# A change to a kernel

A Trainium2 kernel in Tile for eight cores. Each change is traced through the code before it is run; then its result is given, and at the end why.

## The inputs

From the reference program:

~~~python
kernel_name = 'mk_pixart_seq_d1_seqx_r4_5fe24f'
~~~

The reference program's inputs, by name, type and shape, before any split over the cores:

~~~text
x: bfloat16 [16, 256, 256]
cond_1024: bfloat16 [16, 256]
ctx_1024: bfloat16 [16, 256, 256]
L0_xcond_W_mod: bfloat16 [256, 1536]
L0_xcond_b_mod: bfloat16 [1536]
L0_xcond_W_qkv: bfloat16 [256, 768]
L0_xcond_b_qkv: bfloat16 [768]
L0_xcond_W_proj: bfloat16 [256, 256]
L0_xcond_b_proj: bfloat16 [256]
L0_xcond_W_qc: bfloat16 [256, 256]
L0_xcond_b_qc: bfloat16 [256]
L0_xcond_W_kvc: bfloat16 [256, 512]
L0_xcond_b_kvc: bfloat16 [512]
L0_xcond_W_cproj: bfloat16 [256, 256]
L0_xcond_b_cproj: bfloat16 [256]
L0_xcond_W_mlp1: bfloat16 [256, 1024]
L0_xcond_b_mlp1: bfloat16 [1024]
L0_xcond_W_mlp2: bfloat16 [1024, 256]
L0_xcond_b_mlp2: bfloat16 [256]
~~~

## The kernel

This version passes the check below.

~~~python
from concourse import mybir
from concourse.libnrt import PhysicalAddress
from concourse.masks import make_identity
from concourse.replica_groups import get_dma_mask_from_physical, logical_to_physical_core_id
ACT = mybir.ActivationFunctionType
ALU = mybir.AluOpType
AX = mybir.AxisListType
BF = mybir.dt.bfloat16
F32 = mybir.dt.float32
EPS = 1e-6
SAFE = 65536.0
W8 = ("core_a", "core_b", "hbm")
def input_shard_spec():
    return {
        "x": (W8, None, None),
        "cond_1024": (W8, None),
        "ctx_1024": (W8, None, None),
    }
def kernel(tc, ins, outs):
    nc = tc.nc
    out = outs[0]
    g = lambda n: ins["L0_xcond_" + n]
    with (
        tc.sbuf_pool(name="w", bufs=1) as wp,
        tc.psum_pool(name="ps", bufs=2) as pS,
        tc.psum_pool(name="pv", bufs=1) as pV,
        tc.psum_pool(name="pm", bufs=3) as pM,
    ):
        sb = lambda shape, dt, name: wp.tile(shape, dt, name=name)
        bank = lambda name: pM.tile([128, 2, 256], F32, name=name, tag="M")
        bankb = lambda name: pM.tile([128, 2, 512], BF, name=name, tag="M")
        big = lambda name: pS.tile([128, 2, 2, 256], F32, name=name, tag="S")
        xt = [sb([128, 2, 256], BF, f"x{b}") for b in range(2)]
        ct = [sb([128, 2, 256], BF, f"c{b}") for b in range(2)]
        rowsC = sb([4, 128], BF, "rowsC")
        rowsA = sb([18, 128], BF, "rowsA")
        rowsB = sb([14, 128], BF, "rowsB")
        brow = sb([128, 3, 256], BF, "brow")
        bgate = sb([128, 2, 256], BF, "bgate")
        nc.gpsimd.memset(bgate[:], 0.0)
        nc.gpsimd.memset(brow[:], 0.0)
        wmod = sb([128, 2, 1536], BF, "wmod")
        wqkv = sb([128, 2, 768], BF, "wqkv")
        wproj = sb([128, 2, 256], BF, "wproj")
        wqc = sb([128, 2, 256], BF, "wqc")
        wkvc = sb([128, 2, 512], BF, "wkvc")
        wcproj = sb([128, 2, 256], BF, "wcproj")
        wm1 = sb([128, 2, 1024], BF, "wm1")
        wm2 = sb([128, 8, 256], BF, "wm2")
        kc = lambda w: w.rearrange("(k p) n -> p k n", p=128)
        tok = lambda t, b: t[b].rearrange("(p j) d -> p j d", j=2)
        vec = lambda v: v.rearrange("(c p) -> c p", p=128)
        row = lambda v, lo: v[lo:lo + 256].unsqueeze(0)
        with tc.block(schedule_with_timeline_sim=True):
            nc.sync.dma_start(out=xt[0][:], in_=tok(ins["x"], 0))
            nc.scalar.dma_start(out=rowsC[:], in_=ins["cond_1024"].rearrange("b (k p) -> (b k) p", p=128))
            nc.scalar.preload_act_table_set("natural_log_exp_and_others")
            dma = nc.sync.dma_start
            dma(out=wmod[:, :, 0:512], in_=kc(g("W_mod"))[:, :, 0:512])
            dma(out=rowsA[0:12, :], in_=vec(g("b_mod")))
            dma(out=wqkv[:], in_=kc(g("W_qkv")))
            dma(out=rowsA[12:18, :], in_=vec(g("b_qkv")))
            dma(out=xt[1][:], in_=tok(ins["x"], 1))
            dma(out=wmod[:, :, 512:768], in_=kc(g("W_mod"))[:, :, 512:768])
            for i in range(2):
                dma(out=bgate[0:1, i, :], in_=row(g("b_mod"), 512 + 768 * i))
            dma(out=brow[0:1, 0, :], in_=row(g("b_proj"), 0))
            dma(out=wproj[:], in_=kc(g("W_proj")))
            dma(out=ct[0][:], in_=tok(ins["ctx_1024"], 0))
            dma(out=wkvc[:], in_=kc(g("W_kvc")))
            dma(out=rowsB[0:2, :], in_=vec(g("b_qc")))
            dma(out=rowsB[2:6, :], in_=vec(g("b_kvc")))
            dma(out=rowsB[6:14, :], in_=vec(g("b_mlp1")))
            dma(out=wqc[:], in_=kc(g("W_qc")))
            dma(out=ct[1][:], in_=tok(ins["ctx_1024"], 1))
            dma(out=wcproj[:], in_=kc(g("W_cproj")))
            dma(out=brow[0:1, 1, :], in_=row(g("b_cproj"), 0))
            dma(out=wmod[:, :, 768:1536], in_=kc(g("W_mod"))[:, :, 768:1536])
            dma(out=wm2[:], in_=kc(g("W_mlp2")))
            dma(out=brow[0:1, 2, :], in_=row(g("b_mlp2"), 0))
            dma(out=wm1[:], in_=kc(g("W_mlp1")))
            ident = sb([128, 128], BF, "ident")
            make_identity(nc, ident[:])
            ones = sb([128, 128], BF, "ones")
            nc.vector.memset(ones[:], 1.0)
            mhalf = sb([128, 2], F32, "mhalf")
            nc.gpsimd.memset(mhalf[:], -0.5)
            epsb = sb([128, 1], F32, "epsb")
            nc.vector.memset(epsb[:], EPS)
            vaug = {}
            for a in "sc":
                for b in range(2):
                    vaug[a, b] = sb([128, 2, 16, 17], BF, f"vaug{a}{b}")
                    nc.gpsimd.memset(vaug[a, b][:, :, :, 16:17], 1.0)
            blk8b = sb([128, 8], BF, "blk8b")
            blk8 = sb([128, 8], F32, "blk8")
            with nc.allow_low_precision("sums of 0/1 entries"):
                nc.vector.tensor_reduce(blk8b[:], ident[:].rearrange("p (h s) -> p h s", s=16), axis=AX.X, op=ALU.add)
            nc.vector.tensor_copy(blk8[:], blk8b[:])
            prod = sb([128, 4], F32, "prod")
            def stats(src, name, on_pool):
                st = sb([128, 2, 6], F32, name + "st")
                mv = sb([128, 2, 2], F32, name + "mv")
                rs = sb([128, 2], F32, name + "rs")
                for j in range(2):
                    nc.vector.bn_stats(st[:, j, :], src[:, j, :])
                for j in range(2):
                    nc.vector.bn_aggr(mv[:, j, :], st[:, j, :])
                if on_pool:
                    ve = sb([128, 2], F32, name + "ve")
                    nc.vector.tensor_scalar(ve[:], mv[:, :, 1], EPS, None, ALU.add)
                    nc.gpsimd.tensor_tensor(rs[:], ve[:], mhalf[:], ALU.pow)
                else:
                    lv = sb([128, 2], F32, name + "lv")
                    nc.scalar.activation(lv[:], mv[:, :, 1], ACT.Ln, bias=epsb[:])
                    nc.scalar.activation(rs[:], lv[:], ACT.Exp, scale=-0.5)
                return mv, rs
            def norm_T(src, name, xT, on_pool, eng, mod_b=None, on_act_T=False):
                mv, rs = stats(src, name, on_pool)
                xn = sb([128, 2, 256], BF, name + "xn")
                for j in range(2):
                    eng.tensor_scalar(xn[:, j, :], src[:, j, :], mv[:, j, 0:1], rs[:, j:j + 1], ALU.subtract, ALU.mult)
                yield
                tp = bankb(name + "tp")
                tpv = tp[:, 0, :].rearrange("p (c t) -> p c t", c=2)
                for c in range(2):
                    for j in range(2):
                        nc.tensor.transpose(tpv[:, c, j * 128:(j + 1) * 128], xn[:, j, c * 128:(c + 1) * 128], ident[:])
                if mod_b is None:
                    nc.vector.tensor_copy(xT[:], tpv)
                else:
                    i0, b = mod_b
                    for c in range(2):
                        if on_act_T and c:
                            nc.scalar.activation(xT[:, c, :], tpv[:, c, :], ACT.Identity, scale=mod[:, i0 + 2 + c, b:b + 1], bias=mod[:, i0 + c, b:b + 1])
                        else:
                            nc.vector.tensor_scalar(xT[:, c, :], tpv[:, c, :], mod[:, i0 + 2 + c, b:b + 1], mod[:, i0 + c, b:b + 1], ALU.mult, ALU.add)
                yield
            def chan_mm(ps, w, lo, xT):
                for k in range(2):
                    nc.tensor.matmul(ps, lhsT=w[:, k, lo:lo + 128], rhs=xT[:, k, :], start=k == 0, stop=k == 1)
            def tok_mm(ps, w, lo, xT, j, bias, nk=2):
                for k in range(nk):
                    nc.tensor.matmul(ps, lhsT=xT[:, k, j * 128:(j + 1) * 128], rhs=w[:, k, lo:lo + 256], start=k == 0, stop=bias is None and k == nk - 1)
                if bias is not None:
                    nc.tensor.matmul(ps, lhsT=ones[:], rhs=bias, start=False, stop=True)
            def copy(dst, src, on_act):
                if on_act:
                    nc.scalar.copy(dst, src)
                else:
                    nc.vector.tensor_copy(dst, src)
            def make_q(w, lo, xT, bcol, q, n, on_act):
                ps = bank(f"{n}qp")
                for m in range(2):
                    chan_mm(ps[:, m, :], w, lo + m * 128, xT)
                for m in range(2):
                    if on_act and m == 0:
                        nc.scalar.activation(q[:, m, :], ps[:, m, :], ACT.Identity, bias=bcol(m))
                    else:
                        nc.vector.tensor_scalar(q[:, m, :], ps[:, m, :], bcol(m), None, ALU.add)
                yield
            def make_k(w, lo, xT, k, n, on_act):
                ps = bank(f"{n}kp")
                for m in range(2):
                    chan_mm(ps[:, m, :], w, lo + m * 128, xT)
                copy(k[:], ps[:], on_act)
                yield
            def make_v(w, lo, xT, va, n, on_act):
                ps = bank(f"{n}vp")
                for j in range(2):
                    tok_mm(ps[:, j, :], w, lo, xT, j, None)
                copy(va[:, :, :, 0:16], ps[:].rearrange("p j (h d) -> p j h d", d=16), on_act)
                yield
            def sq_max(t, mx, n, eng, on_act=False):
                sq = sb([128, 2, 256], BF, n + "sq")
                if on_act:
                    nc.scalar.activation(sq[:], t[:], ACT.Square)
                else:
                    eng.tensor_tensor(sq[:], t[:], t[:], ALU.mult)
                yield
                ps = bank(n + "np")
                for i in range(4):
                    c, tt = i // 2, i % 2
                    nc.tensor.matmul(ps[:, 0, i * 8:i * 8 + 8], lhsT=sq[:, c, tt * 128:(tt + 1) * 128], rhs=blk8b[:], start=True, stop=True)
                nc.vector.tensor_reduce(mx, ps[:, 0, 0:32], axis=AX.X, op=ALU.max)
                yield
            def guard(n, ai, mx, k, ks, on_act):
                ps = bank(n + "pr")
                for i in range(2):
                    nc.tensor.matmul(ps[:, 0, i * 128:(i + 1) * 128], lhsT=mx[:, i:i + 1].to_broadcast([128, 128]), rhs=ident[:], start=True, stop=True)
                m2 = sb([128, 2], F32, n + "m2")
                rec = sb([128, 1], F32, n + "rec")
                nc.vector.tensor_reduce(m2[:], ps[:, 0, :].rearrange("p (i k) -> p i k", i=2), axis=AX.X, op=ALU.max)
                nc.vector.tensor_scalar(prod[:, ai:ai + 1], m2[:, 0:1], m2[:, 1:2], SAFE, ALU.mult, ALU.max)
                nc.vector.reciprocal(rec[:], prod[:, ai:ai + 1])
                nc.vector.tensor_scalar(rec[:], rec[:], SAFE, None, ALU.mult)
                for c in range(2):
                    if on_act and c:
                        nc.scalar.activation(ks[:, c, :], k[:, c, :], ACT.Copy, scale=rec[:])
                    else:
                        nc.vector.tensor_scalar(ks[:, c, :], k[:, c, :], rec[:], None, ALU.mult)
                yield
            def mask_q(qm, q, order):
                for h in range(8):
                    o = qm[:, :, h, :]
                    if order[h] == "a":
                        nc.scalar.activation(o, q[:], ACT.Copy, scale=blk8[:, h:h + 1])
                    else:
                        eng = nc.vector if order[h] == "v" else nc.gpsimd
                        eng.tensor_scalar(o, q[:], blk8[:, h:h + 1], None, ALU.mult)
                    if h % 4 == 3:
                        yield
            colsA = sb([128, 18], F32, "colsA")
            colsB = sb([128, 14], F32, "colsB")
            sl = sb([128, 2, 2], BF, "sl")
            mod = sb([128, 8, 2], F32, "mod")
            cA = lambda i: colsA[:, i:i + 1]
            cB = lambda i: colsB[:, i:i + 1]
            def mod_cols(i0, src0, name):
                ps = bank(name)
                pv = ps[:, 0, 0:8]
                for i in range(4):
                    for k in range(2):
                        nc.tensor.matmul(pv[:, 2 * i:2 * i + 2], lhsT=wmod[:, k, (src0 + i) * 128:(src0 + i + 1) * 128], rhs=sl[:, :, k], start=k == 0, stop=k == 1)
                nc.vector.tensor_tensor(mod[:, i0:i0 + 4, :], pv.rearrange("p (i b) -> p i b", b=2), colsA[:, src0:4 + src0].unsqueeze(2).to_broadcast([128, 4, 2]), ALU.add)
            def cond_path():
                pc = bankb("cc_ps")
                nc.tensor.transpose(pc[:, 0, 0:4], rowsC[:], ident[0:4, 0:4])
                cc = sb([128, 4], F32, "cc")
                cl = sb([128, 4], F32, "cl")
                ce = sb([128, 4], F32, "ce")
                nc.vector.tensor_scalar(cl[:], pc[:, 0, 0:4], -80.0, None, ALU.max)
                nc.scalar.activation(ce[:], cl[:], ACT.Exp, scale=-1.0)
                nc.vector.tensor_copy(cc[:], pc[:, 0, 0:4])
                nc.vector.tensor_scalar(ce[:], ce[:], 1.0, None, ALU.add)
                nc.vector.reciprocal(ce[:], ce[:])
                nc.vector.tensor_tensor(sl[:].rearrange("p b k -> p (b k)"), ce[:], cc[:], ALU.mult)
                ps = bankb("colsA_ps")
                nc.tensor.transpose(ps[:, 0, 0:18], rowsA[:], ident[0:18, 0:18])
                nc.vector.tensor_copy(colsA[:], ps[:, 0, 0:18])
                for i in (2, 8):
                    nc.vector.tensor_scalar(colsA[:, i:i + 2], colsA[:, i:i + 2], 1.0, None, ALU.add)
                mod_cols(0, 0, "modA")
            def colsB_path():
                pb = bankb("colsB_ps")
                ps = pb[:, 0, :]
                nc.tensor.transpose(ps[:, 0:14], rowsB[:], ident[0:14, 0:14])
                nc.vector.tensor_copy(colsB[:], ps[:, 0:14])
                yield
            sbc = sb([128, 2, 2, 128], BF, "sbc")
            def sbc_path():
                nc.gpsimd.tensor_copy(sbc[:], sl[:].unsqueeze(3).to_broadcast([128, 2, 2, 128]))
                yield
            wpg = [sb([128, 2, 256], BF, f"wpg{b}") for b in range(2)]
            wm2g = [sb([128, 8, 256], BF, f"wm2g{b}") for b in range(2)]
            bpg = [sb([128, 256], BF, f"bpg{b}") for b in range(2)]
            bm2g = [sb([128, 256], BF, f"bm2g{b}") for b in range(2)]
            def gate(b, lo, bi, w, wg, nk, bi2, bg_row, n):
                pb = bank(n)
                ps = pb[:, 0, :]
                for k in range(2):
                    nc.tensor.matmul(ps, lhsT=sbc[:, b, k, :], rhs=wmod[:, k, lo:lo + 256], start=k == 0, stop=False)
                nc.tensor.matmul(ps, lhsT=ones[:], rhs=bgate[:, bi, :], start=False, stop=True)
                gt = sb([128, 256], BF, n + "s")
                nc.vector.tensor_copy(gt[:], ps)
                for k in range(nk):
                    nc.gpsimd.tensor_tensor(wg[:, k, :], w[:, k, :], gt[:], ALU.mult)
                nc.gpsimd.tensor_tensor(bg_row[:], brow[:, bi2, :], gt[:], ALU.mult)
                yield
            def chain(*gens):
                for x in gens:
                    yield from x
            def weave(*gens):
                gens = list(gens)
                while gens:
                    for x in list(gens):
                        if next(x, "end") == "end":
                            gens.remove(x)
                        else:
                            yield
            def drain(x):
                for _ in x:
                    pass
            T = {}
            for b in range(2):
                for nm in ("sx", "tx", "ux", "vx", "sq", "sk", "cq", "ck", "so", "co", "sot", "cot", "sks", "cks"):
                    T[nm, b] = sb([128, 2, 256], BF, f"{nm}{b}")
                for nm in ("sqm", "cqm"):
                    T[nm, b] = sb([128, 2, 8, 256], BF, f"{nm}{b}")
                for nm in ("smx", "cmx"):
                    T[nm, b] = sb([128, 2], BF, f"{nm}{b}")
                for nm in ("x1", "x2"):
                    T[nm, b] = sb([128, 2, 256], F32, f"{nm}{b}")
            def self_prep(b):
                n = f"s{b}"
                a = b == 0
                yield from norm_T(xt[b], n, T["sx", b], not a, nc.vector, (0, b), a)
                yield from make_q(wqkv, 0, T["sx", b], lambda m: cA(12 + m), T["sq", b], n, a)
                yield from make_k(wqkv, 256, T["sx", b], T["sk", b], n, a)
                yield from weave(
                    chain(weave(sq_max(T["sq", b], T["smx", b][:, 0:1], n + "nq", nc.vector), sq_max(T["sk", b], T["smx", b][:, 1:2], n + "nk", nc.vector, a)),
                          guard(n, b, T["smx", b], T["sk", b], T["sks", b], a)),
                    mask_q(T["sqm", b], T["sq", b], "vavpavap" if a else "vvvvvvvp"))
                yield from make_v(wqkv, 512, T["sx", b], vaug["s", b], n, True)
            def ctx_prep(b):
                n = f"t{b}"
                yield from norm_T(ct[b], n, T["tx", b], True, nc.gpsimd)
                yield from make_k(wkvc, 0, T["tx", b], T["ck", b], n, False)
                yield from make_v(wkvc, 256, T["tx", b], vaug["c", b], n, False)
                yield from sq_max(T["ck", b], T["cmx", b][:, 1:2], n + "nk", nc.gpsimd)
            def post_self(b):
                n = f"u{b}"
                while ("s", b, 1) not in done:
                    yield
                ps = bank(f"{n}pp")
                for j in range(2):
                    tok_mm(ps[:, j, :], wpg[b], 0, T["sot", b], j, bpg[b][:])
                nc.vector.tensor_tensor(T["x1", b][:], ps[:], xt[b][:], ALU.add)
                yield
                yield from norm_T(T["x1", b], n, T["ux", b], True, nc.vector)
                yield from make_q(wqc, 0, T["ux", b], lambda m: cB(m), T["cq", b], n, False)
                yield from weave(
                    chain(sq_max(T["cq", b], T["cmx", b][:, 0:1], n + "nq", nc.vector), guard(n, 2 + b, T["cmx", b], T["ck", b], T["cks", b], False)),
                    mask_q(T["cqm", b], T["cq", b], "vvvvvvvp"))
            def post_cross(b):
                n = f"v{b}"
                while ("c", b, 1) not in done:
                    yield
                ps = bank(f"{n}pp")
                for j in range(2):
                    tok_mm(ps[:, j, :], wcproj, 0, T["cot", b], j, brow[:, 1, :])
                nc.vector.tensor_tensor(T["x2", b][:], ps[:], T["x1", b][:], ALU.add)
                yield
                yield from norm_T(T["x2", b], n, T["vx", b], True, nc.vector, (4, b))
            def finish_chunk(a, b, c, pv):
                n = f"f{a}{b}{c}"
                o = T[a + "o", b]
                pvv = pv[:, 0:272].rearrange("p (t h d) -> p t h d", t=2, d=17)
                rec = sb([128, 2, 8], F32, n + "rec")
                nc.vector.reciprocal(rec[:], pvv[:, :, :, 16])
                nc.vector.tensor_tensor(
                    o[:, :, c * 128:(c + 1) * 128].rearrange("p t (h d) -> p t h d", d=16),
                    pvv[:, :, :, 0:16], rec[:].unsqueeze(3).to_broadcast([128, 2, 8, 16]), ALU.mult)
                yield
                tb = bankb(n + "tp")
                tp = tb[:, 0, :]
                for t in range(2):
                    nc.tensor.transpose(tp[:, t * 128:(t + 1) * 128], o[:, t, c * 128:(c + 1) * 128], ident[:])
                bcol = cA(16 + c) if a == "s" else cB(4 + c)
                nc.vector.tensor_scalar(T[a + "ot", b][:, c, :], tp[:, 0:256], bcol, None, ALU.add)
                yield
            order = [("s", 0), ("s", 1), ("c", 0), ("c", 1)]
            tiles = [(a, b, c, hp) for a, b in order for c in range(2) for hp in range(4)]
            g_a = lambda: chain(sbc_path(), colsB_path(), gate(0, 512, 0, wproj, wpg[0], 2, 0, bpg[0], "ga0"), gate(1, 512, 0, wproj, wpg[1], 2, 0, bpg[1], "ga1"))
            g_m = lambda: chain(late_mod(), gate(0, 1280, 1, wm2, wm2g[0], 8, 2, bm2g[0], "gm0"), gate(1, 1280, 1, wm2, wm2g[1], 8, 2, bm2g[1], "gm1"))
            bg_for = {
                ("s", 0): lambda: weave(self_prep(1), chain(g_a(), ctx_prep(0))),
                ("s", 1): lambda: weave(post_self(0), ctx_prep(1)),
                ("c", 0): lambda: weave(post_self(1), g_m()),
                ("c", 1): lambda: post_cross(0),
            }
            def late_mod():
                mod_cols(4, 6, "modM")
                yield
            pvt = {}
            done = set()
            pend = []
            def do_pv(tl, P):
                a, b, c, hp = tl
                if hp == 0:
                    pvt[a, b, c] = pV.tile([128, 512], F32, name=f"pv{a}{b}{c}", tag="V")
                pv = pvt[a, b, c]
                for u in range(2):
                    hl = 2 * hp + u
                    for t in range(2):
                        for kk in range(2):
                            nc.tensor.matmul(pv[:, t * 136 + hl * 17:t * 136 + hl * 17 + 17], lhsT=P[:, kk, u, t * 128:(t + 1) * 128], rhs=vaug[a, b][:, kk, c * 8 + hl, :], start=kk == 0, stop=kk == 1)
                if hp == 3:
                    drain(finish_chunk(a, b, c, pv))
                    done.add((a, b, c))
            cond_path()
            drain(self_prep(0))
            for a, b in order:
                for tl in [t for t in tiles if t[:2] == (a, b)]:
                    _, _, c, hp = tl
                    S = big("S")
                    for kk in range(2):
                        nc.tensor.matmul(S[:, kk, :, :], lhsT=T[a + "ks", b][:, c, kk * 128:(kk + 1) * 128], rhs=T[a + "qm", b][:, c, 2 * hp:2 * hp + 2, :], start=True, stop=True)
                    P = wp.tile([128, 2, 2, 256], BF, name="P", tag="P", bufs=16)
                    nc.scalar.activation(P[:], S[:], ACT.Exp, scale=0.25)
                    pend.append((tl, P))
                bg = bg_for[a, b]()
                while len(pend) > 1:
                    do_pv(*pend.pop(0))
                    for _ in range(3):
                        next(bg, None)
                drain(bg)
            while pend:
                do_pv(*pend.pop(0))
            y = sb([128, 2, 2, 256], BF, "y")
            hT = [sb([128, 8, 256], BF, f"hT{b}") for b in range(2)]
            def mlp1(b):
                for i0 in (0, 4):
                    S = big(f"h{b}{i0}")
                    for i in range(4):
                        chan_mm(S[:, i // 2, i % 2, :], wm1, (i0 + i) * 128, T["vx", b])
                    for i in range(4):
                        nc.scalar.activation(hT[b][:, i0 + i, :], S[:, i // 2, i % 2, :], ACT.Gelu_apprx_tanh, bias=cB(6 + i0 + i))
            def mlp2(b):
                for j in range(2):
                    ps = bank(f"y{b}{j}")
                    tok_mm(ps[:, 0, :], wm2g[b], 0, hT[b], j, bm2g[b][:], nk=8)
                    nc.vector.tensor_tensor(y[:, b, j, :], ps[:, 0, :], T["x2", b][:, j, :], ALU.add)
            drain(post_cross(1))
            mlp1(0)
            mlp1(1)
            mlp2(0)
            mlp2(1)
        every = sb([128, 8, 1024], BF, "every")
        ov = out.rearrange("(r b) (p j) d -> p r b (j d)", r=8, p=128)
        ev = every[:].rearrange("p r (b f) -> p r b f", b=2)
        mine = y[:].rearrange("p b j d -> p (b j d)")
        with tc.collective(replica_groups=[list(range(8))], shared_outs=[every[:]], sems=7) as cc:
            for arm in tc.SwitchCoreId([mybir.EngineType.Pool, mybir.EngineType.SP]):
                r = arm.logical % 8
                phys = lambda i: PhysicalAddress.from_phys(logical_to_physical_core_id(arm.logical - r + i, arm.node_id_4))
                if r == 0:
                    cc.wait_entry_barrier(synchronizes=[])
                    nc.sync.dma_start(out=ov[:, 0], in_=y[:].rearrange("p b j d -> p b (j d)"))
                    for s in range(1, 8):
                        mask = get_dma_mask_from_physical(phys(s).phys, arm.pa.phys)
                        cc.wait_inc(cc.sems[s - 1], bin(mask).count("1"), acquire=[every[:, s]])
                        nc.sync.dma_start(out=ov[:, s], in_=ev[:, s])
                else:
                    dst = phys(0)
                    mask = get_dma_mask_from_physical(arm.pa.phys, dst.phys)
                    cc.remote_dma(every[:, r], mine, remote_sem=cc.sems[r - 1], pid=dst.pnc, routing_id=dst.rid, dma_engine_mask=mask)
~~~

## The check

Each version is built for the chip and then run in the instruction-level simulator with its race detector on. The run must end, and the outputs must be finite and agree with the reference within bounds. A version can fail by a data race, a semaphore race, a deadlock, NaN or inf, wrong values, a read of memory that it has not written, or a refusal by the build. The simulator fills memory that was never written with NaN and refuses most reads of bytes that still belong to an earlier tile. Tile gives a tile its slot at its first write; tiles of one tag take their slots in the order in which the code first writes them, while other ready work may be reordered; a deadlock over slots is found when the kernel is built.

## Change 1, to the kernel above

~~~diff
--- before.py
+++ after.py
@@ -24,16 +24,18 @@
         tc.sbuf_pool(name="w", bufs=1) as wp,
         tc.psum_pool(name="ps", bufs=2) as pS,
         tc.psum_pool(name="pv", bufs=1) as pV,
-        tc.psum_pool(name="pm", bufs=3) as pM,
+        tc.psum_pool(name="pm", bufs=2) as pM,
+        tc.psum_pool(name="pn", bufs=1) as pN,
     ):
         sb = lambda shape, dt, name: wp.tile(shape, dt, name=name)
-        bank = lambda name: pM.tile([128, 2, 256], F32, name=name, tag="M")
-        bankb = lambda name: pM.tile([128, 2, 512], BF, name=name, tag="M")
+        bank = lambda name, pool=None: (pool or pM).tile([128, 2, 256], F32, name=name, tag="M")
+        bankb = lambda name, pool=None: (pool or pM).tile([128, 2, 512], BF, name=name, tag="M")
         big = lambda name: pS.tile([128, 2, 2, 256], F32, name=name, tag="S")
         xt = [sb([128, 2, 256], BF, f"x{b}") for b in range(2)]
         ct = [sb([128, 2, 256], BF, f"c{b}") for b in range(2)]
         rowsC = sb([4, 128], BF, "rowsC")
-        rowsA = sb([18, 128], BF, "rowsA")
+        rowsM = sb([12, 128], BF, "rowsM")
+        rowsA = sb([6, 128], BF, "rowsA")
         rowsB = sb([14, 128], BF, "rowsB")
         brow = sb([128, 3, 256], BF, "brow")
         bgate = sb([128, 2, 256], BF, "bgate")
@@ -57,9 +59,9 @@
             nc.scalar.preload_act_table_set("natural_log_exp_and_others")
             dma = nc.sync.dma_start
             dma(out=wmod[:, :, 0:512], in_=kc(g("W_mod"))[:, :, 0:512])
-            dma(out=rowsA[0:12, :], in_=vec(g("b_mod")))
+            dma(out=rowsM[:], in_=vec(g("b_mod")))
             dma(out=wqkv[:], in_=kc(g("W_qkv")))
-            dma(out=rowsA[12:18, :], in_=vec(g("b_qkv")))
+            dma(out=rowsA[:], in_=vec(g("b_qkv")))
             dma(out=xt[1][:], in_=tok(ins["x"], 1))
             dma(out=wmod[:, :, 512:768], in_=kc(g("W_mod"))[:, :, 512:768])
             for i in range(2):
@@ -85,6 +87,9 @@
             nc.vector.memset(ones[:], 1.0)
             mhalf = sb([128, 2], F32, "mhalf")
             nc.gpsimd.memset(mhalf[:], -0.5)
+            warm = bank("warm", pN)
+            for i in range(44):
+                nc.tensor.matmul(warm[:, 0, 0:128], lhsT=ones[:], rhs=ones[:], start=True, stop=True)
             epsb = sb([128, 1], F32, "epsb")
             nc.vector.memset(epsb[:], EPS)
             vaug = {}
@@ -115,13 +120,13 @@
                     nc.scalar.activation(lv[:], mv[:, :, 1], ACT.Ln, bias=epsb[:])
                     nc.scalar.activation(rs[:], lv[:], ACT.Exp, scale=-0.5)
                 return mv, rs
-            def norm_T(src, name, xT, on_pool, eng, mod_b=None, on_act_T=False):
+            def norm_T(src, name, xT, on_pool, eng, mod_b=None, on_act_T=False, pool=None):
                 mv, rs = stats(src, name, on_pool)
                 xn = sb([128, 2, 256], BF, name + "xn")
                 for j in range(2):
                     eng.tensor_scalar(xn[:, j, :], src[:, j, :], mv[:, j, 0:1], rs[:, j:j + 1], ALU.subtract, ALU.mult)
                 yield
-                tp = bankb(name + "tp")
+                tp = bankb(name + "tp", pool)
                 tpv = tp[:, 0, :].rearrange("p (c t) -> p c t", c=2)
                 for c in range(2):
                     for j in range(2):
@@ -159,47 +164,42 @@
                     else:
                         nc.vector.tensor_scalar(q[:, m, :], ps[:, m, :], bcol(m), None, ALU.add)
                 yield
-            def make_k(w, lo, xT, k, n, on_act):
-                ps = bank(f"{n}kp")
+            def make_k(w, lo, xT, k, n, on_act, pool=None):
+                ps = bank(f"{n}kp", pool)
                 for m in range(2):
                     chan_mm(ps[:, m, :], w, lo + m * 128, xT)
                 copy(k[:], ps[:], on_act)
                 yield
-            def make_v(w, lo, xT, va, n, on_act):
-                ps = bank(f"{n}vp")
+            def make_v(w, lo, xT, va, n, on_act, pool=None):
+                ps = bank(f"{n}vp", pool)
                 for j in range(2):
                     tok_mm(ps[:, j, :], w, lo, xT, j, None)
                 copy(va[:, :, :, 0:16], ps[:].rearrange("p j (h d) -> p j h d", d=16), on_act)
                 yield
-            def sq_max(t, mx, n, eng, on_act=False):
-                sq = sb([128, 2, 256], BF, n + "sq")
-                if on_act:
-                    nc.scalar.activation(sq[:], t[:], ACT.Square)
-                else:
-                    eng.tensor_tensor(sq[:], t[:], t[:], ALU.mult)
-                yield
-                ps = bank(n + "np")
+            def head_max(sq, mx, n, pool=None):
+                ps = bank(n + "np", pool)
                 for i in range(4):
                     c, tt = i // 2, i % 2
                     nc.tensor.matmul(ps[:, 0, i * 8:i * 8 + 8], lhsT=sq[:, c, tt * 128:(tt + 1) * 128], rhs=blk8b[:], start=True, stop=True)
                 nc.vector.tensor_reduce(mx, ps[:, 0, 0:32], axis=AX.X, op=ALU.max)
                 yield
-            def guard(n, ai, mx, k, ks, on_act):
+            def sq_max(t, mx, n, eng, pool=None):
+                sq = sb([128, 2, 256], BF, n + "sq")
+                eng.tensor_tensor(sq[:], t[:], t[:], ALU.mult)
+                yield
+                yield from head_max(sq, mx, n, pool)
+            def guard(n, ai, mx, k, ks):
                 ps = bank(n + "pr")
-                for i in range(2):
+                for i in (1, 0):
                     nc.tensor.matmul(ps[:, 0, i * 128:(i + 1) * 128], lhsT=mx[:, i:i + 1].to_broadcast([128, 128]), rhs=ident[:], start=True, stop=True)
                 m2 = sb([128, 2], F32, n + "m2")
                 rec = sb([128, 1], F32, n + "rec")
                 nc.vector.tensor_reduce(m2[:], ps[:, 0, :].rearrange("p (i k) -> p i k", i=2), axis=AX.X, op=ALU.max)
                 nc.vector.tensor_scalar(prod[:, ai:ai + 1], m2[:, 0:1], m2[:, 1:2], SAFE, ALU.mult, ALU.max)
                 nc.vector.reciprocal(rec[:], prod[:, ai:ai + 1])
-                nc.vector.tensor_scalar(rec[:], rec[:], SAFE, None, ALU.mult)
-                for c in range(2):
-                    if on_act and c:
-                        nc.scalar.activation(ks[:, c, :], k[:, c, :], ACT.Copy, scale=rec[:])
-                    else:
-                        nc.vector.tensor_scalar(ks[:, c, :], k[:, c, :], rec[:], None, ALU.mult)
-                yield
+                last["ks", ai] = nc.vector.tensor_scalar(ks[:], k[:], rec[:], SAFE, ALU.mult, ALU.mult)
+                yield
+            last = {}
             def mask_q(qm, q, order):
                 for h in range(8):
                     o = qm[:, :, h, :]
@@ -210,19 +210,25 @@
                         eng.tensor_scalar(o, q[:], blk8[:, h:h + 1], None, ALU.mult)
                     if h % 4 == 3:
                         yield
-            colsA = sb([128, 18], F32, "colsA")
+            colsA = sb([128, 6], F32, "colsA")
             colsB = sb([128, 14], F32, "colsB")
             sl = sb([128, 2, 2], BF, "sl")
             mod = sb([128, 8, 2], F32, "mod")
             cA = lambda i: colsA[:, i:i + 1]
             cB = lambda i: colsB[:, i:i + 1]
-            def mod_cols(i0, src0, name):
-                ps = bank(name)
+            c1 = sb([1, 4, 2], BF, "cone")
+            nc.vector.memset(c1[:, 0:2], 0.0)
+            nc.vector.memset(c1[:, 2:4], 1.0)
+            def mod_cols(i0, src0, name, pool=None):
+                ps = bank(name, pool)
                 pv = ps[:, 0, 0:8]
                 for i in range(4):
+                    o = pv[:, 2 * i:2 * i + 2]
                     for k in range(2):
-                        nc.tensor.matmul(pv[:, 2 * i:2 * i + 2], lhsT=wmod[:, k, (src0 + i) * 128:(src0 + i + 1) * 128], rhs=sl[:, :, k], start=k == 0, stop=k == 1)
-                nc.vector.tensor_tensor(mod[:, i0:i0 + 4, :], pv.rearrange("p (i b) -> p i b", b=2), colsA[:, src0:4 + src0].unsqueeze(2).to_broadcast([128, 4, 2]), ALU.add)
+                        nc.tensor.matmul(o, lhsT=wmod[:, k, (src0 + i) * 128:(src0 + i + 1) * 128], rhs=sl[:, :, k], start=k == 0, stop=False)
+                    nc.tensor.matmul(o, lhsT=rowsM[:], rhs=ident[0:12, src0 + i:src0 + i + 1].to_broadcast([12, 2]), start=False, stop=False)
+                    nc.tensor.matmul(o, lhsT=ones[0:1, :], rhs=c1[:, i, :], start=False, stop=True)
+                last["mod", i0] = nc.vector.tensor_copy(mod[:, i0:i0 + 4, :], pv.rearrange("p (i b) -> p i b", b=2))
             def cond_path():
                 pc = bankb("cc_ps")
                 nc.tensor.transpose(pc[:, 0, 0:4], rowsC[:], ident[0:4, 0:4])
@@ -235,14 +241,12 @@
                 nc.vector.tensor_scalar(ce[:], ce[:], 1.0, None, ALU.add)
                 nc.vector.reciprocal(ce[:], ce[:])
                 nc.vector.tensor_tensor(sl[:].rearrange("p b k -> p (b k)"), ce[:], cc[:], ALU.mult)
-                ps = bankb("colsA_ps")
-                nc.tensor.transpose(ps[:, 0, 0:18], rowsA[:], ident[0:18, 0:18])
-                nc.vector.tensor_copy(colsA[:], ps[:, 0, 0:18])
-                for i in (2, 8):
-                    nc.vector.tensor_scalar(colsA[:, i:i + 2], colsA[:, i:i + 2], 1.0, None, ALU.add)
                 mod_cols(0, 0, "modA")
+                ps = bankb("colsA_ps", pN)
+                nc.tensor.transpose(ps[:, 0, 0:6], rowsA[:], ident[0:6, 0:6])
+                nc.scalar.copy(colsA[:], ps[:, 0, 0:6])
             def colsB_path():
-                pb = bankb("colsB_ps")
+                pb = bankb("colsB_ps", pN)
                 ps = pb[:, 0, :]
                 nc.tensor.transpose(ps[:, 0:14], rowsB[:], ident[0:14, 0:14])
                 nc.vector.tensor_copy(colsB[:], ps[:, 0:14])
@@ -256,7 +260,7 @@
             bpg = [sb([128, 256], BF, f"bpg{b}") for b in range(2)]
             bm2g = [sb([128, 256], BF, f"bm2g{b}") for b in range(2)]
             def gate(b, lo, bi, w, wg, nk, bi2, bg_row, n):
-                pb = bank(n)
+                pb = bank(n, pN)
                 ps = pb[:, 0, :]
                 for k in range(2):
                     nc.tensor.matmul(ps, lhsT=sbc[:, b, k, :], rhs=wmod[:, k, lo:lo + 256], start=k == 0, stop=False)
@@ -291,23 +295,52 @@
                     T[nm, b] = sb([128, 2], BF, f"{nm}{b}")
                 for nm in ("x1", "x2"):
                     T[nm, b] = sb([128, 2, 256], F32, f"{nm}{b}")
-            def self_prep(b):
-                n = f"s{b}"
-                a = b == 0
-                yield from norm_T(xt[b], n, T["sx", b], not a, nc.vector, (0, b), a)
-                yield from make_q(wqkv, 0, T["sx", b], lambda m: cA(12 + m), T["sq", b], n, a)
-                yield from make_k(wqkv, 256, T["sx", b], T["sk", b], n, a)
-                yield from weave(
-                    chain(weave(sq_max(T["sq", b], T["smx", b][:, 0:1], n + "nq", nc.vector), sq_max(T["sk", b], T["smx", b][:, 1:2], n + "nk", nc.vector, a)),
-                          guard(n, b, T["smx", b], T["sk", b], T["sks", b], a)),
-                    mask_q(T["sqm", b], T["sq", b], "vavpavap" if a else "vvvvvvvp"))
-                yield from make_v(wqkv, 512, T["sx", b], vaug["s", b], n, True)
+            def self_prep_0():
+                n, q, k = "s0", T["sq", 0], T["sk", 0]
+                yield from norm_T(xt[0], n, T["sx", 0], False, nc.vector, (0, 0), True)
+                pq = bank(f"{n}qp")
+                pk = bank(f"{n}kp")
+                for m in range(2):
+                    chan_mm(pq[:, m, :], wqkv, m * 128, T["sx", 0])
+                for m in range(2):
+                    chan_mm(pk[:, m, :], wqkv, 256 + m * 128, T["sx", 0])
+                qsq = sb([128, 2, 256], BF, n + "qsq")
+                ksq = sb([128, 2, 256], BF, n + "ksq")
+                for m in range(2):
+                    nc.vector.tensor_scalar(q[:, m, :], pq[:, m, :], cA(m), None, ALU.add)
+                for m in range(2):
+                    nc.scalar.activation(qsq[:, m, :], pq[:, m, :], ACT.Square, bias=cA(m))
+                nc.scalar.activation(ksq[:], pk[:], ACT.Square)
+                nc.scalar.copy(k[:], pk[:])
+                drain(head_max(qsq, T["smx", 0][:, 0:1], n + "nq", pN))
+                drain(head_max(ksq, T["smx", 0][:, 1:2], n + "nk"))
+                drain(guard(n, 0, T["smx", 0], k, T["sks", 0]))
+                drain(mask_q(T["sqm", 0], q, "vvvvavva"))
+                drain(make_v(wqkv, 512, T["sx", 0], vaug["s", 0], n, True))
+            def self_prep_1():
+                b, n = 1, "s1"
+                with tc.issue_after(last["mod", 0].ins):
+                    g0 = norm_T(xt[b], n, T["sx", b], True, nc.vector, (0, b), False)
+                    next(g0)
+                with tc.issue_after(last["ks", 0].ins):
+                    yield from g0
+                yield from make_q(wqkv, 0, T["sx", b], lambda m: cA(m), T["sq", b], n, False)
+                yield from make_k(wqkv, 256, T["sx", b], T["sk", b], n, False)
+                yield from sq_max(T["sk", b], T["smx", b][:, 1:2], n + "nk", nc.vector)
+                yield from sq_max(T["sq", b], T["smx", b][:, 0:1], n + "nq", nc.vector)
+                yield from guard(n, b, T["smx", b], T["sk", b], T["sks", b])
+                yield from mask_q(T["sqm", b], T["sq", b], "vvvvvvvv")
+                yield from make_v(wqkv, 512, T["sx", b], vaug["s", b], n, False)
             def ctx_prep(b):
                 n = f"t{b}"
-                yield from norm_T(ct[b], n, T["tx", b], True, nc.gpsimd)
-                yield from make_k(wkvc, 0, T["tx", b], T["ck", b], n, False)
-                yield from make_v(wkvc, 256, T["tx", b], vaug["c", b], n, False)
-                yield from sq_max(T["ck", b], T["cmx", b][:, 1:2], n + "nk", nc.gpsimd)
+                with tc.issue_after(last["ks", 0].ins):
+                    g0 = norm_T(ct[b], n, T["tx", b], True, nc.gpsimd, pool=pN)
+                    next(g0)
+                yield
+                yield from g0
+                yield from make_k(wkvc, 0, T["tx", b], T["ck", b], n, False, pN)
+                yield from make_v(wkvc, 256, T["tx", b], vaug["c", b], n, False, pN)
+                yield from sq_max(T["ck", b], T["cmx", b][:, 1:2], n + "nk", nc.gpsimd, pN)
             def post_self(b):
                 n = f"u{b}"
                 while ("s", b, 1) not in done:
@@ -320,8 +353,8 @@
                 yield from norm_T(T["x1", b], n, T["ux", b], True, nc.vector)
                 yield from make_q(wqc, 0, T["ux", b], lambda m: cB(m), T["cq", b], n, False)
                 yield from weave(
-                    chain(sq_max(T["cq", b], T["cmx", b][:, 0:1], n + "nq", nc.vector), guard(n, 2 + b, T["cmx", b], T["ck", b], T["cks", b], False)),
-                    mask_q(T["cqm", b], T["cq", b], "vvvvvvvp"))
+                    chain(sq_max(T["cq", b], T["cmx", b][:, 0:1], n + "nq", nc.vector), guard(n, 2 + b, T["cmx", b], T["ck", b], T["cks", b])),
+                    mask_q(T["cqm", b], T["cq", b], "vvvvvvvv"))
             def post_cross(b):
                 n = f"v{b}"
                 while ("c", b, 1) not in done:
@@ -346,7 +379,7 @@
                 tp = tb[:, 0, :]
                 for t in range(2):
                     nc.tensor.transpose(tp[:, t * 128:(t + 1) * 128], o[:, t, c * 128:(c + 1) * 128], ident[:])
-                bcol = cA(16 + c) if a == "s" else cB(4 + c)
+                bcol = cA(4 + c) if a == "s" else cB(4 + c)
                 nc.vector.tensor_scalar(T[a + "ot", b][:, c, :], tp[:, 0:256], bcol, None, ALU.add)
                 yield
             order = [("s", 0), ("s", 1), ("c", 0), ("c", 1)]
@@ -354,13 +387,13 @@
             g_a = lambda: chain(sbc_path(), colsB_path(), gate(0, 512, 0, wproj, wpg[0], 2, 0, bpg[0], "ga0"), gate(1, 512, 0, wproj, wpg[1], 2, 0, bpg[1], "ga1"))
             g_m = lambda: chain(late_mod(), gate(0, 1280, 1, wm2, wm2g[0], 8, 2, bm2g[0], "gm0"), gate(1, 1280, 1, wm2, wm2g[1], 8, 2, bm2g[1], "gm1"))
             bg_for = {
-                ("s", 0): lambda: weave(self_prep(1), chain(g_a(), ctx_prep(0))),
+                ("s", 0): lambda: weave(self_prep_1(), chain(g_a(), ctx_prep(0))),
                 ("s", 1): lambda: weave(post_self(0), ctx_prep(1)),
                 ("c", 0): lambda: weave(post_self(1), g_m()),
                 ("c", 1): lambda: post_cross(0),
             }
             def late_mod():
-                mod_cols(4, 6, "modM")
+                mod_cols(4, 6, "modM", pN)
                 yield
             pvt = {}
             done = set()
@@ -379,7 +412,7 @@
                     drain(finish_chunk(a, b, c, pv))
                     done.add((a, b, c))
             cond_path()
-            drain(self_prep(0))
+            drain(self_prep_0())
             for a, b in order:
                 for tl in [t for t in tiles if t[:2] == (a, b)]:
                     _, _, c, hp = tl
~~~

### Trace

1. Hunks in diff order.
- Pools: `pM` drops to `bufs=2`, `pN` is new with `bufs=1`; `bank`/`bankb` take a pool.
- `rowsA` [18,128] splits into `rowsM` [12,128] and `rowsA` [6,128], with their DMAs.
- `warm`: 44 matmuls into a `pN` tile.
- `norm_T`, `make_k`, `make_v` gain `pool`; `sq_max` splits off `head_max`; `guard` loses `on_act`, swaps its two matmuls, fuses the scaling and fills `last`.
- `colsA` shrinks to 6 columns; `c1` [1,4,2] is new; `mod_cols` adds the bias and the one by matmul.
- `cond_path` moves the `colsA` transpose after `mod_cols`, in `pN`; `colsB_path`, `gate` and `late_mod` use `pN`.
- `self_prep` splits in two; `issue_after` is added there and in `ctx_prep`; value-bias index 16+c becomes 4+c.

2. PSUM space. `big` is 128 × 4096 bytes, two banks, times 2 = 4 banks. `pV` is 1, `pM` 2, `pN` 1. The sum is 8 of 8, as before. SBUF growth is two extra 512-byte squares against the two `sq` tiles they replace, plus small rows: negligible.

3. Names and arguments. `sq_max(..., nc.gpsimd, pN)` lands on `pool`; `make_k(..., False, pN)` likewise; all `guard` calls have five arguments. `last = {}` is bound before any generator runs. The tile named `c1` is `ct[1]`; the new one is named "cone", so there is no collision. `drain` is defined before `self_prep_0` is called.

4. Index remap. `rowsA` now holds `b_qkv` rows 0..5: q is 0,1, k 2,3, v 4,5. `cA(m)` is q and `cA(4 + c)` is v. `cB(4 + c)` reads rowsB 2:6 at its v half, unchanged.

5. `mod_cols(0,0)`: for i=0, two K=128 matmuls, then `lhsT=rowsM[:]`, rhs `ident[0:12, 0:1]` broadcast to [12,2], giving rowsM[0,m] in both batch columns. Then `ones[0:1,:]` with `c1[:, 0, :]` = 0. For i=2 the row is 2 and c1 is 1, replacing the old `+1` on columns 2,3. For src0=6, i=2,3 pick rows 8,9 and add 1, replacing the `8` case. The result is the same apart from rounding; 1.0 and identity entries are exact in bf16. All c1 bytes are written by the memsets of 0:2 and 2:4, and rowsM by its full DMA.

6. Could group i+1's `start=True` clear bits while group i waits for `rowsM`? Per the Trainium skill's PSUM page a second opening clears the whole bank's bits, so an interleaving would lose the partial sum. All these writes are TensorE writes into one bank of one tile, which Tile keeps in queue order, and matmuls complete in program order per the TensorE page. Group 0 stops before group 1 starts.

7. Are the K=12 and K=1 matmuls a different row tile from K=128? All operands start at partition 0, so the row position is 0 in each, and their rows overlap. The documented hazard concerns different row tiles side by side in one mode, such as positions 0 and 32. No row position other than 0 appears here. The exact treatment of mixed K is not spelled out, so some doubt remains on this bank.

8. `guard`: columns 128:256 first, then 0:128, each `start=True, stop=True`. The second clears bits, not data, and nothing accumulates; the reduce then reads all 256 columns. `tensor_scalar(ks[:], k[:], rec[:], SAFE, mult, mult)` is a pointer scalar plus an immediate: k·rec·65536, with rec ≤ 1/65536. No overflow, and the value is unchanged.

9. Does the removed separate `rec` multiply leave a stale read? `reciprocal` writes rec before the fused op, and Tile tracks that dependency. Legal.

10. `self_prep_0`: `pq` and `pk` are both open, filling pM's two slots. pM order is cc, modA, s0tp, qp, kp, s0nk np, pr, vp. The np tile takes the slot of qp, released after the two DVE adds and two ACT squares; these need only `colsA`, copied by ACT from pN. `pr` takes kp's slot, released after `ksq` and the k copy, both traced earlier. No reader of an older tile depends on a newer one.

11. pN order: warm, colsA_ps, s0nq np, colsB, then ga0, ga1, the ctx tiles, and in a later phase modM, gm0, gm1. Warm has no reader, so its slot frees after matmul 44; colsA_ps frees after `nc.scalar.copy`; s0nq needs qsq, which needs colsA, an earlier tile. Each later tile is written and read within one generator step. Every edge points back in the code, so no slot cycle forms, even where weave alternates pM and pN.

12. DVE and ACT both read `pq`: can they collide in the bank? Cross-engine same-bank pairs are serialised by Tile.

13. Squares: `activation(qsq, pq, Square, bias=cA(m))` is (q+b)², what was formerly squared from q up to bf16 rounding. It feeds only a guard at 65536, so the value effect is slight. Each half of `qsq` is written before `head_max`.

14. `issue_after`: in `self_prep_1` the second block contains a yield, so the context stays open while weave steps the other branch. That step is `sbc_path`, a GpSimd copy, which is not on DVE, so it gets no edge. The next `self_prep_1` step closes the block before `ctx_prep` opens its own, and the intervening contexts do not cross. Edges target `last["mod", 0]` and `last["ks", 0]`, both traced before the background starts; no forward edge exists.

15. Removed Pool entries from the masks: "vvvvavva" has eight letters, so all eight heads of `sqm` are written; "vvvvvvvv" likewise. `sks` is written whole by the fused op. `vaug` is filled by `make_v`, with the ones column memset earlier.

16. Warm operands: `ones` is memset first; output 128 columns of one bank. Nothing reads it.

17. Weighing. Slots, indices, accumulation order and scaling all close. The riskiest new access is the K=12/K=1 accumulation in `mod_cols`, closed by TensorE queue order on one bank with every operand starting at partition 0. The forecast is that the version passes.

Verdict before the run: it passes the check (chance of passing: 78 in 100).

### Result

The version passed the check.

## Why change 1 passed

A near version deadlocked:

~~~text
concourse.bass_interp.DeadlockException: Deadlock detected!
Tile c1_229 (needed by I-230, InstMemset from kernel.py::220) is waiting for a slot of tag 'c1' (without tag= or offset=, a tile's tag is its name) of pool 'w' (bufs=1); all of that tag's slots are held by c1_112.
If the tiles on a line above must be live at the same time, raise bufs= for their tag or give some of them another tag.
Core 0, ins I-296, InstMatmult from kernel.py::230 deadlocked waiting for instruction I-230, InstMemset from kernel.py::220 to complete in instruction I-296
[cut]
~~~

From that version to this one:

~~~diff
--- before.py
+++ after.py
@@ -217,5 +217,5 @@
             cA = lambda i: colsA[:, i:i + 1]
             cB = lambda i: colsB[:, i:i + 1]
-            c1 = sb([1, 4, 2], BF, "c1")
+            c1 = sb([1, 4, 2], BF, "cone")
             nc.vector.memset(c1[:, 0:2], 0.0)
             nc.vector.memset(c1[:, 2:4], 1.0)
~~~

The place where this change could most easily have broken is the name of its new constant tile. `sb` passes its third argument as the tile's name, and the message states the rule: without `tag=` or `offset=`, a tile's tag is its name. Pool `w` has `bufs=1`.

The list `ct` already creates `sb([128, 2, 256], BF, f"c{b}")`, so `ct[1]` holds the only slot of tag `c1`. It stays live, because `ctx_prep(1)` reads `ct[b]` much later, in the `("s", 1)` phase.

In the near version the new tile was also named "c1". Its first write, the memset of `c1`, waited for the slot held by `c1_112`, and a matmul, likely the one with `rhs=c1[:, i, :]` in `mod_cols`, waited for that memset. The reader of the held tile comes after work that needs `mod`, so the wait likely closes on itself; the message is cut before that end of the cycle.

`sb([1, 4, 2], BF, "cone")` gives the constant its own tag, and the Python variable name `c1` plays no part. The other new sites hold too: PSUM is 4 + 1 + 2 + 1 = 8 banks, and `pN` tiles are first written in code order with each reader able to finish before the next tile needs the slot.

On a chip. No chip run of this version is shown, and a pass in the simulator leaves that open.

The trace in hindsight. The forecast was right. Step 3 decided it: the tile named `c1` is `ct[1]`, and "the new one is named "cone", so there is no collision". Steps 2, 10 and 11 close the slot questions of the split pool.

Step 2 is false in "two extra 512-byte squares": each square is [128, 2, 256] in BF, 2 × 256 × 2 = 1024 bytes per partition, the size of the `sq` tile that it replaces, so the squares add nothing. The pM order in step 10 is right for the prologue, which is all that it lists.

Step 14 holds: `next(g0)` uses up the first yield of `norm_T`, so the yield inside the second block is the first that `weave` sees from `self_prep_1`. The step taken while that block is open is therefore `sbc_path`, and the next step of `self_prep_1` closes the block before `colsB_path` runs.

The result settles step 7's doubt for the simulator only.

To carry over. When a change adds a tile to a `bufs=1` pool whose tag defaults to its name, expand every formatted name in that pool, such as `f"c{b}"`, and check that the new name matches none whose tile is still to be read.
